# A change to a kernel

A Trainium2 kernel in raw Bass for eight cores. Each change is traced through the code before it is run; then its result is given, and at the end why.

## The inputs

From the reference program:

~~~python
kernel_name = 'mk_perceiver_d1_seqx_r4_0a1b65'
~~~

The reference program's inputs, by name, type and shape, before any split over the cores:

~~~text
x: float32 [8, 64, 256]
ctx_1024: float32 [8, 1601, 256]
L0_xattn_Wq: float32 [256, 256]
L0_xattn_Wk: float32 [256, 256]
L0_xattn_Wv: float32 [256, 256]
L0_xattn_gru_wih: float32 [768, 256]
L0_xattn_gru_whh: float32 [768, 256]
L0_xattn_gru_bih: float32 [768]
L0_xattn_gru_bhh: float32 [768]
L0_xattn_slot_norm_w: float32 [256]
L0_xattn_input_norm_w: float32 [256]
L0_attn_Wq: float32 [256, 1024]
L0_attn_Wkv: float32 [256, 2048]
L0_attn_Wout: float32 [1024, 256]
L0_attn_b_out: float32 [256]
L0_attn_pos_emb: float32 [64, 64]
L0_ffn_gate_w: float32 [256, 8]
L0_ffn_gate_up_w: float32 [8, 256, 1024]
L0_ffn_down_w: float32 [8, 512, 256]
~~~

## The kernel

This version passes the check below. Parts that the changes do not touch are left out, as marked.

~~~python
from contextlib import ExitStack
import numpy as np
import concourse.bass as bass
from concourse import mybir
ALU = mybir.AluOpType
ACT = mybir.ActivationFunctionType
AX_X = mybir.AxisListType.X
F32 = mybir.dt.float32
F16 = mybir.dt.float16
I16 = mybir.dt.int16
P = 128
WS = 64.0
MAGIC = 12582912.0
HIGH = ((0, 0), (1, 0))
LOW = ((0, 1),)
PASSES = HIGH + LOW
ITERS = 3
BITS = (32, 16, 8, 4, 2, 1)
def perceiver_program(nc, d, shapes):
    N, D, M, H, DH, E, F = shapes
    C = D // P
    MT = M // P + 1
    MR = MT - 1
    TAIL = M - MR * P
# ... lines 25 to 27 left out
    KC = H * DH // P
    TA = 512 // N
    FH = F // C
    ST = 2
    LATE = 4
    with ExitStack() as ctx:
        def sb(name, shape, dt=F32):
            return ctx.enter_context(nc.sbuf_tensor(name, shape, dt))
# ... lines 36 to 45 stand in the diff
        idle16 = sb("idle16", [P, 512], F16)
        x_in = sb("x_in", [P, P])
        x1 = sb("x1", [P, P])
        x1b = sb("x1b", [P, P])
# ... lines 50 to 60 left out
        X = arena1[:, 0:MT * C * (P + 1)].rearrange("p (t c n) -> p t c n", t=MT, c=C)
# ... lines 62 to 110 left out
        aqk32 = sb("aqk32", [P, 2, C, H * DH])
        aqk16 = sb("aqk16", [P, 2, 2, C, H * DH], F16)
        junk = aqk16[:].rearrange("p w a c n -> p (w a c n)")[:, 0:MT * D].rearrange("p (t n) -> p t n", t=MT)
        sq = aqk16[:].bitcast(F32).rearrange("p w a c n -> p (w a c n)")[:, MT * D // 2:][:, 0:ST * D].rearrange(
            "p (t c n) -> p t c n", t=ST, c=C)
# ... lines 116 to 124 stand in the diff
                   aqk16[:].bitcast(F32).rearrange("p w a c n -> p (w a c n)")]
        gu_late = [t[:, 0:GU].rearrange("p (c h g n) -> p c h g n", c=C, h=C, g=2) for t in flat_of]
        dn_late = [t[:, GU:GU + DN].rearrange("p (k c n) -> p k c n", k=F // P, c=C) for t in flat_of]
        gw = sb("gw", [P, C, E])
# ... lines 129 to 133 left out
        def over(words, dt=F32):
            nonlocal base
            part = arena2[:, base:base + words]
            base += words
            return part if dt == F32 else part.bitcast(dt)
        KN = KC * N
        xT16 = over(C * N, F16).rearrange("p (a n) -> p a n", a=2)
        xT32 = over(C * N)
        qT = over(KN).rearrange("p (t n) -> p t n", t=KC)
# ... lines 143 to 154 stand in the diff
        hsum = over(KC)
        x3T = over(C * N)
        lg8 = over(E)
        eq = over(E)
        pick = over(2 * E).rearrange("p (r e) -> p r e", r=2)
        top = over(8)
        share = over(E)
        th = over(2 * FH).rearrange("p (k n) -> p k n", k=2)
        sg = over(2 * FH).rearrange("p (k n) -> p k n", k=2)
        hid = over(2 * FH).rearrange("p (k n) -> p k n", k=2)
        hidT = over(2 * C * P).rearrange("p (k c n) -> p k c n", k=2, c=C)
        in_x, in_const, in_wqk, in_cols, in_iw, in_wv, in_wih, in_whh = (
            sem(n) for n in ("in_x", "in_const", "in_wqk", "in_cols", "in_iw", "in_wv", "in_wih", "in_whh"))
        in_X = [sem(f"in_X{k}") for k in range(3)]
        in_aqk, in_av, in_wo, in_pos, in_bo, in_gw = (
            sem(n) for n in ("in_aqk", "in_av", "in_wo", "in_pos", "in_bo", "in_gw"))
        in_ex = [sem(f"in_ex{e}") for e in range(E)]
        stored = sem("stored")
        names = """pool_made tail_clear ident16_done ln_agg ln_sums ln_var_done ln_r_done ln_done ln_turned
            A_full A_scaled A_hi A_lo ih_full ih_hi ih_lo hh_hi hh_lo b_lo iw_scaled
            idle_made XT_full XT_hi XT_lo ssq_act sq_done ssq_dve ssq_eps rinv_ready rms_done aw_scaled aw_hi aw_lo
            h_ready h16_hi h16_lo hsq_done ms_full ms_read hr_ready diag_done rb_full rb_ready
            q_full q_hi q_lo sc_full rr_done rr_late sc_read peaked shifted shift_done exp_done summed inverted weighed
# ... lines 178 to 184 stand in the diff
        (pool_made, tail_clear, ident16_done, ln_agg, ln_sums, ln_var_done, ln_r_done, ln_done, ln_turned,
         A_full, A_scaled, A_hi, A_lo, ih_full, ih_hi, ih_lo, hh_hi, hh_lo, b_lo, iw_scaled,
         idle_made, XT_full, XT_hi, XT_lo, ssq_act, sq_done, ssq_dve, ssq_eps, rinv_ready, rms_done, aw_scaled, aw_hi, aw_lo,
         h_ready, h16_hi, h16_lo, hsq_done, ms_full, ms_read, hr_ready, diag_done, rb_full, rb_ready,
         q_full, q_hi, q_lo, sc_full, rr_done, rr_late, sc_read, peaked, shifted, shift_done, exp_done, summed, inverted,
# ... lines 190 to 196 stand in the diff
        SC = bank[:, 0:2, :].rearrange("p b n -> p (b n)")[:, 0:MT * N].rearrange("p (t n) -> p t n", n=N)
        U = bank[:, 2, 0:P + 1]
        R, Z = bank[:, 3, 0:C * N], bank[:, 5, 0:C * N]
        NX, NH = bank[:, 4, 0:C * N], bank[:, 4, C * N:2 * C * N]
        T, Q = bank[:, 6, 0:P], bank[:, 6, P:P + C * N]
# ... lines 202 to 212 stand in the diff
        OUT = bank[:, 5, 0:P]
        SPREAD_AT = 4
        halves = ((0, TA), (TA, MT))
        parts = ((0, TA // 2), (TA // 2, TA), (TA, MT))
# ... lines 217 to 219 left out
        XTP = [bank[:, 3 + g % 3, 0:C * (t1 - t0) * P].rearrange("p (c n) -> p c n", c=C)
               for g, (t0, t1) in enumerate(pairs)]
        block = ctx.enter_context(nc.Block())
        @block.sync
        def _(sp):
            sp.dma_start(x_in[:], d["x"]).then_inc(in_x, 16)
            sp.dma_start(const[:], d["const"]).then_inc(in_const, 16)
            for k, (t0, t1) in enumerate(loads):
                sp.dma_start(X[:, t0:t1, :, 0:P], d["ctx_main"][:, t0:t1]).then_inc(in_X[k], 16)
            sp.wait_ge(tail_clear, 1)
            sp.dma_start(X[0:TAIL, MR, :, 0:P], d["ctx_tail"]).then_inc(in_X[2], 16)
            sp.dma_start(at["wv"], d["wv"]).then_inc(in_wv, 16)
            sp.dma_start(at["wihT"], d["wihT"]).then_inc(in_wih, 16)
# ... lines 233 to 239 stand in the diff
            sp.dma_start(wo[:], d["wo"]).then_inc(in_wo, 16)
            for e in range(E):
                if e == LATE:
                    sp.wait_ge(aw_lo, 2 * C)
# ... lines 244 to 250 stand in the diff
            sp.dma_start(d["out"], y_out[:]).then_inc(stored, 16)
            sp.wait_ge(stored, 16)
        @block.gpsimd
        def _(pool):
# ... lines 255 to 261 left out
            pool.memset(one_row[:], 1.0).then_inc(pool_made, 1)
            pool.memset(reset[:], 1.0).then_inc(pool_made, 1)
            pool.wait_ge(pool_made, 4)
            pool.memset(reset[:, :, 0:1], 0.0).then_inc(pool_made, 1)
# ... lines 266 to 269 left out
            def low_weights(k):
                w, c = divmod(k, C)
                pool.wait_ge(aw_hi, k + 1)
                pool.tensor_tensor(aqk16[:, w, 1, c], aqk32[:, w, c], aqk16[:, w, 0, c],
                                   ALU.subtract).then_inc(aw_lo, 1)
# ... lines 275 to 279 left out
            for c in range(C):
                pool.wait_ge(A_hi, c + 1)
                pool.tensor_tensor(A16[:, 1, c], A32[:, c], A16[:, 0, c], ALU.subtract).then_inc(A_lo, 1)
# ... lines 283 to 285 left out
            for s in range(ITERS):
# ... lines 287 to 293 left out
                pool.wait_ge(rb_ready, s + 1)
                pool.tensor_tensor(rr[:, t0:t1], rinv[:, t0:t1].unsqueeze(2).broadcast_to([P, t1 - t0, N]),
                                   rb[:].unsqueeze(1).broadcast_to([P, t1 - t0, N]), ALU.mult).then_inc(rr_late, 1)
                if s:
# ... lines 298 to 308 stand in the diff
            act.dma_start(at["wqk"], d["wqk"]).then_inc(in_wqk, 16)
            act.dma_start(iw_row[:], d["iw_row"].broadcast_to([P, D])).then_inc(in_iw, 16)
            act.dma_start(cols[:], d["cols"]).then_inc(in_cols, 16)
            def high_context(g):
                t0, t1 = pairs[g]
                act.wait_ge(XT_full, g + 1)
                act.activation(XT16[:, 0, :, t0 * P:t1 * P], XTP[g], ACT.Copy).then_inc(XT_hi, 1)
            def square_rows(t0, t1):
                for t in range(t0, t1):
                    ins = act.activation(junk[:, t].rearrange("p (c n) -> p c n", c=C), X[:, t, :, 0:P], ACT.Square,
                                         accum_out=ms[:, t:t + 1])
                ins.then_inc(ssq_act, 1)
            act.wait_ge(in_X[0], 16)
            square_rows(0, TA // 2)
            for c in range(C):
                act.wait_ge(A_scaled, c + 1)
                act.activation(A16[:, 0, c], A32[:, c], ACT.Copy).then_inc(A_hi, 1)
            def high_hh(c):
                act.wait_ge(in_whh, 16)
                act.activation(whh16[:, 0, c], whhT[:, c], ACT.Copy, scale=WS).then_inc(hh_hi, 1)
            def high_ih(c):
# ... lines 330 to 332 left out
                act.activation(wih16[:, 0, c, 512:G], FOLD[c][1], ACT.Copy,
                               scale=iw_ws[:, c:c + 1]).then_inc(ih_hi, 1)
            def square_state(s):
                act.wait_ge(h_ready, s + 1)
                act.activation(hsq[:], h32[:, s], ACT.Square, scale=float(D) ** -0.5).then_inc(hsq_done, 1)
            def high_query(s):
                act.wait_ge(q_full, s + 1)
                act.activation(q16[:, 0], Q, ACT.Copy, scale=1.0 / WS).then_inc(q_hi, 1)
            def take_rb(s):
                act.wait_ge(rb_full, s + 1)
                act.activation(rb[:], RB, ACT.Copy).then_inc(rb_ready, 1)
            def scale_weights(k):
                w, c = divmod(k, C)
                act.wait_ge(in_aqk, 16)
                act.activation(aqk32[:, w, c], aqk32[:, w, c], ACT.Copy, scale=WS).then_inc(aw_scaled, 1)
                act.wait_ge(aw_scaled, k + 1)
                act.activation(aqk16[:, w, 0, c], aqk32[:, w, c], ACT.Copy).then_inc(aw_hi, 1)
            for s in range(ITERS):
# ... lines 351 to 368 left out
                for k in range(2):
                    t0, t1 = parts[k]
                    act.wait_ge(shifted, 2 * s + k + 1)
                    act.activation(e32[:, t0:t1], e32[:, t0:t1], ACT.Exp,
                                   scale=float(D) ** -0.5).then_inc(exp_done, 1)
                act.wait_ge(shift_done, s + 1)
                for t in range(*parts[2]):
                    ins = act.activation(e32[:, t], e32[:, t], ACT.Exp, scale=float(D) ** -0.5,
                                         bias=shift[:, t:t + 1], accum_out=sm[:, t:t + 1])
                ins.then_inc(exp_done, 1)
# ... lines 379 to 386 left out
                act.activation(u16[:, 0], T, ACT.Copy).then_inc(u_hi, 1)
                act.wait_ge(r_full, s + 1)
                act.activation(rz[:, 0:C], R.rearrange("p (c n) -> p c n", n=N), ACT.Tanh,
                               scale=0.5 / WS).then_inc(r_tanh, 1)
                act.wait_ge(z_full, s + 1)
                act.activation(rz[:, C:2 * C], Z.rearrange("p (c n) -> p c n", n=N), ACT.Tanh,
                               scale=0.5 / WS).then_inc(z_tanh, 1)
                act.wait_ge(n_sum, s + 1)
# ... lines 395 to 431 stand in the diff
                act.wait_ge(hT_full, e + 1)
                act.activation(hidT[:, e % 2].rearrange("p c n -> p (c n)"), HT[e % 2], ACT.Copy).then_inc(hT_done, 1)
            for e in range(E):
# ... lines 435 to 437 left out
                act.activation(th[:, e % 2], UP[e % UPS][:, 0:FH], ACT.Tanh, scale=0.5).then_inc(th_done, 1)
                if e == 0:
                    act.wait_ge(e2_in, 1)
                    act.activation(top[:, 3:4], top[:, 2:3], ACT.Exp).then_inc(e2_out, 1)
# ... lines 442 to 446 left out
        def _(pe):
            def split(out, stat, mov, first, last, passes=PASSES):
                todo = [(c, a, b) for a, b in passes for c in range(C)]
                for i, (c, a, b) in enumerate(todo):
                    ins = pe.matmul(out, stat(a, c), mov(b, c), start=(first and i == 0),
                                    stop=(last and i == len(todo) - 1))
                return ins
            def idle(b, n):
                for _ in range(n):
                    pe.matmul(bank[:, b, :], idle16[:, 0:P], idle16[:], start=True, stop=True)
# ... lines 457 to 459 left out
            def ln_turn(n):
                pe.wait_ge(ln_done, n + 1)
                pe.transpose(T, xn[:], ident).then_inc(ln_turned, 1)
# ... lines 463 to 545 left out
            def gates_of_update(s):
                def share(out, g0, passes, last):
                    for g in range(C):
                        col = (g0 + g) * P
                        ins = split(out[:, g * N:(g + 1) * N], lambda a, c: wih16[:, a, c, col:col + P],
# ... lines 551 to 572 left out
            for s in range(ITERS):
# ... lines 574 to 602 left out
                pe.transpose(T, upd[:], ident).then_inc(uT_full, 1)
# ... lines 604 to 606 left out
                else:
                    idle(0, 2)
                gates_of_update(s)
                idle(0, 6)
            pe.wait_ge(h_ready, ITERS + 1)
            pe.transpose(T, h32[:, ITERS], ident).then_inc(h_turned, 1)
            idle(0, 4)
            ln_means(1)
            idle(0, 7)
            ln_turn(1)
            idle(0, 3)
# ... lines 618 to 628 stand in the diff
                for r in range(2):
# ... lines 630 to 677 stand in the diff
            ln_turn(2)
            idle(0, 2)
            def up(e):
# ... lines 681 to 702 left out
            pe.wait_ge(x3T_done, 1)
# ... lines 704 to 708 left out
            last.then_inc(logits_full, 1)
# ... lines 710 to 719 left out
        def _(dve):
            steps = [0]
            def link(ins):
                steps[0] += 1
                ins.then_inc(step, 1)
# ... lines 725 to 728 left out
            def ln_apply(n, src):
# ... lines 730 to 733 left out
                dve.scalar_tensor_tensor(ln_var[:, n:n + 1], ln_md[:, n, 0:1], ln_md[:, n, 0:1], ln_ve[:, n:n + 1],
                                         ALU.mult, ALU.add).then_inc(ln_var_done, 1)
# ... lines 736 to 741 left out
            dve.tensor_copy(ident16[:], ident).then_inc(ident16_done, 1)
            ln_apply(0, x_in[:])
            dve.wait_ge(in_iw, 16)
            dve.tensor_scalar(iw_row[:], iw_row[:], WS, None, ALU.mult).then_inc(iw_scaled, 1)
# ... lines 746 to 753 left out
            dve.tensor_scalar(h_ws[:], T, WS, None, ALU.mult).then_inc(h_ws_done, 1)
# ... lines 755 to 757 left out
            dve.tensor_tensor(h16[:, 0, 1].rearrange("p c n -> p (c n)"), h32[:, 0],
                              h16[:, 0, 0].rearrange("p c n -> p (c n)"), ALU.subtract).then_inc(h16_lo, 1)
            def state_scale_start(s):
                dve.wait_ge(ms_full, s + 1)
                dve.tensor_scalar(hms[0:N], HMS, 1e-6, None, ALU.add).then_inc(ms_read, 1)
            def state_scale_end(s):
                dve.wait_ge(hr_ready, s + 1)
                dve.tensor_scalar(diag[0:N], ident[0:N, 0:N], hr[0:N], None, ALU.mult).then_inc(diag_done, 1)
            def low_query(s):
                dve.wait_ge(q_hi, s + 1)
                dve.scalar_tensor_tensor(q16[:, 1], Q, 1.0 / WS, q16[:, 0], ALU.mult, ALU.subtract).then_inc(q_lo, 1)
            def bc(t):
                return t.unsqueeze(2).broadcast_to([P, t.shape[1], N])
            def row_rms():
                for c in range(C):
                    dve.tensor_tensor(X[:, 0:MR, c, P], ms_eps[:, 0:MR], rinv[:, 0:MR], ALU.mult)
                    ins = dve.tensor_tensor(X[0:TAIL, MR, c, P:P + 1], ms_eps[0:TAIL, MR:MT], rinv[0:TAIL, MR:MT],
                                            ALU.mult)
                ins.then_inc(rms_done, 1)
# ... lines 777 to 782 left out
            def softmax(s):
                first, middle, last = parts
# ... lines 785 to 787 left out
                def peak(n, part):
                    t0, t1 = part
                    dve.wait_ge(sc_read, 3 * s + n + 1)
                    dve.reduce_max(mx[:, t0:t1], e32[:, t0:t1], AX_X).then_inc(peaked, 1)
                def shift_down(n, part):
                    t0, t1 = part
                    dve.wait_ge(peaked, 3 * s + n + 1)
                    dve.tensor_tensor(e32[:, t0:t1], e32[:, t0:t1], bc(mx[:, t0:t1]), ALU.subtract).then_inc(shifted, 1)
# ... lines 796 to 846 left out
            def take_update(s):
# ... lines 848 to 851 left out
                dve.tensor_tensor(u16[:, 1], T, u16[:, 0], ALU.subtract).then_inc(u_lo, 1)
            def new_state(s):
# ... lines 854 to 857 left out
                dve.scalar_tensor_tensor(cand[:], g1[:], 0.5, NX, ALU.mult, ALU.add).then_inc(n_sum, 1)
# ... lines 859 to 863 left out
                dve.scalar_tensor_tensor(h32[:, s + 1], zh[:], 0.5, mix[:], ALU.mult, ALU.add).then_inc(h_ready, 1)
                if s + 1 < ITERS:
                    flat = "p c n -> p (c n)"
                    dve.scalar_tensor_tensor(h16[:, s + 1, 0].rearrange(flat), zh[:], 0.5, mix[:], ALU.mult,
                                             ALU.add).then_inc(h16_hi, 1)
                    dve.wait_ge(h_ready, s + 2)
                    dve.wait_ge(h16_hi, s + 2)
                    dve.tensor_tensor(h16[:, s + 1, 1].rearrange(flat), h32[:, s + 1],
                                      h16[:, s + 1, 0].rearrange(flat), ALU.subtract).then_inc(h16_lo, 1)
            def biases():
# ... lines 874 to 878 left out
                dve.scalar_tensor_tensor(bias16[:, 1], bias32[:], WS, bias16[:, 0], ALU.mult, ALU.subtract).then_inc(b_lo, 1)
                dve.tensor_scalar(iw_ws[:], cols[:, C:2 * C], WS, None, ALU.mult).then_inc(iw_scaled, 1)
            def low_state_weights(c):
                dve.wait_ge(hh_hi, c + 1)
                dve.scalar_tensor_tensor(whh16[:, 1, c], whhT[:, c], WS, whh16[:, 0, c], ALU.mult,
                                         ALU.subtract).then_inc(hh_lo, 1)
            def low_context(g):
                t0, t1 = pairs[g]
                dve.wait_ge(XT_hi, g + 1)
                dve.tensor_tensor(XT16[:, 1, :, t0 * P:t1 * P], XTP[g], XT16[:, 0, :, t0 * P:t1 * P],
                                  ALU.subtract).then_inc(XT_lo, 1)
            def row_scale(k):
# ... lines 891 to 894 left out
                dve.tensor_scalar(ms_eps[:, t0:t1], ms[:, t0:t1], 1.0 / D, 1e-6, ALU.mult, ALU.add).then_inc(ssq_eps, 1)
            for s in range(ITERS):
# ... lines 897 to 904 left out
                if s == 0:
                    low_context(EARLY)
                    dve.wait_ge(sq_done, ST)
                    dve.reduce_sum(ms[:, MT - ST:MT], sq[:, 0:ST].rearrange("p t c n -> p t (c n)"),
                                   AX_X).then_inc(ssq_dve, 1)
# ... lines 910 to 919 left out
                if s == 0:
                    for c in range(C):
# ... lines 922 to 924 left out
                        dve.scalar_tensor_tensor(wih16[:, 1, c, 512:G], FOLD[c][1], iw_ws[:, c:c + 1],
                                                 wih16[:, 0, c, 512:G], ALU.mult, ALU.subtract).then_inc(ih_lo, 1)
# ... lines 927 to 931 left out
            link(dve.tensor_tensor(x1[:], x_in[:], T, ALU.add))
            ln_statistics(1, x1[:])
            dve.wait_ge(in_bo, 16 * C)
            dve.tensor_tensor(x1b[:], x1[:], bo[:], ALU.add).then_inc(x1b_done, 1)
            ln_apply(1, x1[:])
# ... lines 937 to 947 stand in the diff
                if half_steps[g]:
                    dve.wait_ge(half_step[g], half_steps[g])
                half_steps[g] += 1
                op(g).then_inc(half_step[g], 1)
# ... lines 952 to 1042 stand in the diff
            ln_statistics(2, x2[:])
            ln_apply(2, x2[:])
            dve.wait_ge(logits_full, 1)
            link(dve.tensor_copy(lg8, bank[:, 6, 128:128 + E]))
            for r in range(2):
                link(dve.reduce_max(top[:, r:r + 1], lg8, AX_X))
                link(dve.scalar_tensor_tensor(eq, lg8, top[:, r:r + 1], rank, ALU.is_equal, ALU.mult))
                link(dve.reduce_max(top[:, 2:3], eq, AX_X))
                link(dve.tensor_scalar(pick[:, r], rank, top[:, 2:3], None, ALU.is_equal))
                if r == 0:
                    link(dve.scalar_tensor_tensor(lg8, pick[:, r], -3e38, lg8, ALU.mult, ALU.add))
            dve.tensor_tensor(top[:, 2:3], top[:, 1:2], top[:, 0:1], ALU.subtract).then_inc(e2_in, 1)
# ... lines 1055 to 1059 left out
            dve.wait_ge(e2_out, 1)
# ... lines 1061 to 1073 left out
            dve.wait_ge(down_done, E)
            dve.tensor_tensor(y_out[:], x2[:], OUT, ALU.add).then_inc(y_done, 1)
def kernel(x, ctx_1024, L0_xattn_Wq, L0_xattn_Wk, L0_xattn_Wv, L0_xattn_gru_wih, L0_xattn_gru_whh, L0_xattn_gru_bih,
# ... lines 1077 to 1080 left out
    B, N, D = x.shape
    M = ctx_1024.shape[1]
    DH = L0_attn_pos_emb.shape[0]
    HD = L0_attn_Wq.shape[1]
    H = HD // DH
    E, F = L0_ffn_gate_up_w.shape[0], L0_ffn_down_w.shape[1]
    C, MR, KC, FH = D // P, M // P, HD // P, F // (D // P)
    def lay(a):
        return np.ascontiguousarray(a)
    def rows(a):
        a = np.asarray(a)
        return lay(a.reshape(-1, P, a.shape[-1]).transpose(1, 0, 2))
    def column(v):
        return np.asarray(v).reshape(-1, P).T
    token = np.arange(P) % N
    same = (token[:, None] == token[None, :]).astype(np.float32)
# ... lines 1097 to 1103 stand in the diff
    shared = {
        "const": lay(const),
        "wqk": lay(np.stack([rows(L0_xattn_Wq), rows(L0_xattn_Wk)], axis=1).reshape(P, -1)),
        "wv": rows(L0_xattn_Wv).reshape(P, -1),
        "wihT": rows(np.asarray(L0_xattn_gru_wih).T).reshape(P, -1),
        "whhT": rows(np.asarray(L0_xattn_gru_whh).T).reshape(P, -1),
        "cols": lay(np.concatenate([column(v) for v in (L0_xattn_slot_norm_w, L0_xattn_input_norm_w,
                                                        L0_xattn_gru_bih, L0_xattn_gru_bhh)], axis=1)),
        "iw_row": lay(np.asarray(L0_xattn_input_norm_w).reshape(1, D)),
        "aqk": lay(np.stack([rows(L0_attn_Wq), rows(wkv[:, :HD])], axis=1)),
# ... lines 1114 to 1138 left out
~~~

## The check

Each version is built for the chip and then run in the instruction-level simulator with its race detector on. The run must end, and the outputs must be finite and agree with the reference within bounds. A version can fail by a data race, a semaphore race, a deadlock, NaN or inf, wrong values, a read of memory that it has not written, or a refusal by the build. The simulator fills memory that was never written with NaN and refuses most reads of bytes that still belong to an earlier tile.

## Change 1, to the kernel above

~~~diff
--- before.py
+++ after.py
@@ -36,10 +36,10 @@
         def sem(name):
             return ctx.enter_context(nc.semaphore(name))
         bank = ctx.enter_context(nc.psum_tensor("bank", [P, 8, 512], F32))
-        const = sb("const", [P, 2 * P + N + E])
+        const = sb("const", [P, 2 * P + N + 1 + E])
         ident, avg = (const[:, i * P:(i + 1) * P] for i in range(2))
-        vpos = const[:, 2 * P:2 * P + N]
-        rank = const[:, 2 * P + N:]
+        vpos = const[:, 2 * P:2 * P + N + 1]
+        rank = const[:, 2 * P + N + 1:]
         ident16 = sb("ident16", [P, P], F16)
         ones = sb("ones", [P, P])
         minus_half = sb("minus_half", [P, 16])
@@ -116,9 +116,10 @@
         av = sb("av", [P, C, 2, H * DH // 2])
         wo = sb("wo", [P, KC, C, P])
         bo = sb("bo", [P, P])
-        kp = sb("kp", [P, KC, 2, N])
+        kT = sb("kT", [P, KC, N])
+        pos_tab = sb("pos_tab", [P, N])
         reset = sb("reset", [P, KC, N])
-        one_row = sb("one_row", [P, KC, N])
+        one_row = sb("one_row", [P, KC, N + 1])
         gu_early = sb("gu_early", [P, LATE, C, C, 2, FH])
         dn_early = sb("dn_early", [P, LATE, F // P, C, P])
         flat_of = [aqk32[:].rearrange("p w c n -> p (w c n)"), arena1[:], arena1[:, GU + DN:],
@@ -143,12 +144,15 @@
         v32 = over(H * DH // 2)
         gate = over(KN).rearrange("p (t n) -> p t n", t=KC)
         pos = over(KN).rearrange("p (t n) -> p t n", t=KC)
-        fl = over(KN).rearrange("p (t n) -> p t n", t=KC)
+        N1 = N + 1
+        KN1 = KC * N1
+        fl = over(KN1).rearrange("p (t n) -> p t n", t=KC)
         fr = over(KN).rearrange("p (t n) -> p t n", t=KC)
         lg = over(KN).rearrange("p (t n) -> p t n", t=KC)
-        shift16 = over(KN // 2, I16).rearrange("p (t n) -> p t n", t=KC)
-        mask = over(len(BITS) * KN // 2, I16).rearrange("p (b t n) -> p b t n", b=len(BITS), t=KC)
-        tab = over(2 * 2 * KN).rearrange("p (a k t n) -> p a k t n", a=2, k=2, t=KC)
+        shift16 = over(KN1 // 2, I16).rearrange("p (t n) -> p t n", t=KC)
+        mask = over(len(BITS) * KN1 // 2, I16).rearrange("p (b t n) -> p b t n", b=len(BITS), t=KC)
+        tab = over(2 * KN1).rearrange("p (a t n) -> p a t n", a=2, t=KC)
+        ends = over(2 * KN).rearrange("p (k t n) -> p k t n", k=2, t=KC)
         aT = over(KN).rearrange("p (u n) -> p u n", u=KC // 2)
         oT = over(KN).rearrange("p (r u n) -> p r u n", r=2, u=KC // 2)
         hmax = over(KC)
@@ -178,7 +182,8 @@
             a_done h_ws_done U_full upd_done uT_full u_hi u_lo
             r_full n_full z_full r_tanh z_tanh n_sum n_tanh
             h_turned x1b_done x_split_hi x_split_lo xT32_done q_proj k_proj v_proj q_taken k_taken v_taken
-            sim_full gate_tanh tab0_made tab1_made moved picked logit_done p_exp p_done aT_full aT_done
+            sim_full gate_tanh gate_made pads_made tab_made moved picked ends_made slope_done cope_added
+            logit_done p_exp p_done aT_full aT_done
             o_full o_done y_full x3T_done logits_full e2_in e2_out
             up_full th_done sg_done hid_done hT_full hT_done down_done y_done mask_made step""".split()
         S = {n: sem(n) for n in names}
@@ -190,7 +195,8 @@
          weighed, a_done, h_ws_done, U_full, upd_done, uT_full, u_hi, u_lo,
          r_full, n_full, z_full, r_tanh, z_tanh, n_sum, n_tanh,
          h_turned, x1b_done, x_split_hi, x_split_lo, xT32_done, q_proj, k_proj, v_proj, q_taken, k_taken,
-         v_taken, sim_full, gate_tanh, tab0_made, tab1_made, moved, picked, logit_done, p_exp, p_done, aT_full,
+         v_taken, sim_full, gate_tanh, gate_made, pads_made, tab_made, moved, picked, ends_made, slope_done, cope_added,
+         logit_done, p_exp, p_done, aT_full,
          aT_done, o_full, o_done, y_full, x3T_done, logits_full, e2_in, e2_out,
          up_full, th_done, sg_done, hid_done, hT_full, hT_done, down_done, y_done, mask_made, step) = (S[n] for n in names)
         half_step = [sem(f"half_step{g}") for g in range(2)]
@@ -202,11 +208,16 @@
         FOLD = ((bank[:, 6, :], bank[:, 7, 512 - (G - 512):]), (bank[:, 4, :], bank[:, 5, 0:G - 512]))
         LN = bank[:, 7, 0:2]
         HMS, RB = bank[0:N, 7, 8:9], bank[:, 7, 64:64 + N]
-        QP, KP, VP = bank[:, 0, :], bank[:, 1, :], bank[:, 2, :]
-        SE = bank[:, 3:5, :].rearrange("p b (t k n) -> p (b t) k n", k=2, n=N)
-        AT = [bank[:, 5 + g, 0:2 * P] for g in range(2)]
-        O = bank[:, 0:2, :]
-        Y = bank[:, 2, 0:P]
+        HT4 = KC // 2
+        HN = HT4 * N
+        hv = [slice(g * HT4, (g + 1) * HT4) for g in range(2)]
+        QP, KP = ([bank[:, 2 * w + g, 0:HN] for g in range(2)] for w in range(2))
+        SIM = [bank[:, 4 + g, 0:HN].rearrange("p (t n) -> p t n", n=N) for g in range(2)]
+        EP = [bank[:, 6 + g, 0:HN].rearrange("p (t n) -> p t n", n=N) for g in range(2)]
+        VP = bank[:, 0, :]
+        AT = [bank[:, 2 + g, 0:2 * P] for g in range(2)]
+        O = [[bank[:, b, 0:HN // 2] for b in pair] for pair in ((0, 1), (5, 6))]
+        Y = bank[:, 4, 0:P]
         UPS = 3
         UP = [bank[:, k, :] for k in range(UPS)]
         HT = [bank[:, 3 + k, 0:C * P] for k in range(2)]
@@ -233,7 +244,7 @@
             sp.dma_start(at["whhT"], d["whhT"]).then_inc(in_whh, 16)
             sp.dma_start(aqk32[:], d["aqk"]).then_inc(in_aqk, 16)
             sp.dma_start(av[:], d["av"]).then_inc(in_av, 16)
-            sp.dma_start(kp[:, :, 1, :], d["pos"].unsqueeze(1).broadcast_to([P, KC, N])).then_inc(in_pos, 16)
+            sp.dma_start(pos_tab[:], d["pos"]).then_inc(in_pos, 16)
             for h in range(C):
                 sp.dma_start(bo[h * N:(h + 1) * N, :], d["bo"][h].broadcast_to([N, P])).then_inc(in_bo, 16)
             sp.dma_start(gw[:], d["gw"]).then_inc(in_gw, 16)
@@ -244,7 +255,7 @@
                 elif e == LATE + 1:
                     sp.wait_ge(h_ready, ITERS + 1)
                 elif e == LATE + 3:
-                    sp.wait_ge(k_proj, 1)
+                    sp.wait_ge(k_proj, 2)
                 sp.dma_start(gu_of(e), d["gu"][e]).then_inc(in_ex[e], 16)
                 sp.dma_start(dn_of(e), d["dn"][e]).then_inc(in_ex[e], 16)
             sp.wait_ge(y_done, 1)
@@ -298,11 +309,6 @@
                     for k in range((s - 1) * C, s * C):
                         low_weights(k)
             ln_scale(1)
-            for g in range(2):
-                hs = slice(g * KC // 2, (g + 1) * KC // 2)
-                pool.wait_ge(tab0_made, g + 1)
-                pool.tensor_tensor(tab[:, 0, 1, hs, 0:N - 1], tab[:, 0, 0, hs, 1:N], tab[:, 0, 0, hs, 0:N - 1],
-                                   ALU.subtract).then_inc(tab1_made, 1)
             ln_scale(2)
         @block.scalar
         def _(act):
@@ -395,37 +401,55 @@
                 act.activation(new[:], cand[:], ACT.Tanh, scale=1.0 / WS).then_inc(n_tanh, 1)
             act.wait_ge(ln_turned, 2)
             act.activation(xT16[:, 0], T, ACT.Copy).then_inc(x_split_hi, 1)
-            act.wait_ge(q_proj, 1)
-            act.activation(qT.rearrange("p t n -> p (t n)"), QP, ACT.Copy, scale=1.0 / WS).then_inc(q_taken, 1)
-            HT4 = KC // 2
             for g in range(2):
-                hs = slice(g * HT4, (g + 1) * HT4)
-                act.wait_ge(sim_full, 1)
-                act.activation(gate[:, hs], SE[:, hs, 0], ACT.Tanh, scale=0.5 * DH ** -0.5).then_inc(gate_tanh, 1)
+                act.wait_ge(q_proj, g + 1)
+                act.activation(qT[:, hv[g]], QP[g].rearrange("p (t n) -> p t n", n=N), ACT.Copy,
+                               scale=1.0 / WS).then_inc(q_taken, 1)
+            def half_gates(g):
+                act.wait_ge(sim_full, g + 1)
+                act.activation(gate[:, hv[g]], SIM[g], ACT.Tanh, scale=0.5).then_inc(gate_tanh, 1)
+            def both_tables(g):
+                act.activation(tab[:, 0, hv[g], 0:N], EP[g], ACT.Copy)
+                act.activation(tab[:, 1, hv[g], 0:N], EP[g], ACT.Copy).then_inc(tab_made, 1)
+            half_gates(0)
+            both_tables(0)
+            half_gates(1)
+            act.wait_ge(gate_tanh, 2)
+            act.activation(gate[:, hv[1]], gate[:, hv[1]], ACT.Copy, bias=0.5, scale=0.5).then_inc(gate_made, 1)
+            both_tables(1)
+            def move(g, i):
+                cur, first = i % 2, BITS[i]
+                act.wait_ge(picked, 2 * i + g + 1)
+                act.activation(tab[:, 1 - cur, hv[g], first:], tab[:, cur, hv[g], first:], ACT.Copy).then_inc(moved, 1)
             for g in range(2):
-                hs = slice(g * HT4, (g + 1) * HT4)
-                act.activation(tab[:, 0, 0, hs], SE[:, hs, 1], ACT.Copy).then_inc(tab0_made, 1)
+                move(g, 0)
             act.wait_ge(v_proj, 1)
             act.activation(v32, VP, ACT.Copy).then_inc(v_taken, 1)
-            def move(g, i):
-                cur = i % 2
-                hs = slice(g * HT4, (g + 1) * HT4)
-                act.wait_ge(picked, 2 * i + g + 1)
-                act.activation(tab[:, 1 - cur, :, hs], tab[:, cur, :, hs], ACT.Copy).then_inc(moved, 1)
-            for i in range(len(BITS) - 2):
+            for i in range(1, len(BITS) - 2):
                 for g in range(2):
                     move(g, i)
+            for g in range(2):
+                act.wait_ge(picked, 2 * (len(BITS) - 2) + g + 1)
+                for k in range(2):
+                    ins = act.activation(ends[:, k, hv[g]], tab[:, 0, hv[g], k:k + N], ACT.Copy)
+                ins.then_inc(ends_made, 1)
             act.wait_ge(logit_done, 1)
             for t in range(HT4):
-                ins = act.activation(lg[:, t], lg[:, t], ACT.Exp, bias=hmax[:, t:t + 1], accum_out=hsum[:, t:t + 1])
+                ins = act.activation(lg[:, t], SIM[0][:, t], ACT.Exp, bias=hmax[:, t:t + 1], accum_out=hsum[:, t:t + 1])
             ins.then_inc(p_exp, 1)
             act.wait_ge(logit_done, 2)
             act.activation(lg[:, HT4:], lg[:, HT4:], ACT.Exp).then_inc(p_exp, 1)
-            for g in range(2):
+            def take_turned(g):
                 act.wait_ge(aT_full, g + 1)
                 act.activation(aT[:, 2 * g:2 * g + 2], AT[g].rearrange("p (u n) -> p u n", u=2), ACT.Copy).then_inc(aT_done, 1)
-            act.wait_ge(o_full, 1)
-            act.activation(oT[:, 0].rearrange("p u n -> p (u n)"), O[:, 0, 0:KN // 2], ACT.Copy).then_inc(o_done, 1)
+            def take_heads(g):
+                act.wait_ge(o_full, g + 1)
+                act.activation(oT[:, 0, 2 * g:2 * g + 2], O[g][0].rearrange("p (u n) -> p u n", n=N),
+                               ACT.Copy).then_inc(o_done, 1)
+            take_turned(0)
+            take_turned(1)
+            take_heads(0)
+            take_heads(1)
             act.wait_ge(ln_turned, 3)
             act.activation(x3T, T, ACT.Copy).then_inc(x3T_done, 1)
             def take_hidden(e):
@@ -618,11 +642,27 @@
             pe.wait_ge(x_split_hi, 1)
             pe.wait_ge(x_split_lo, 1)
             pe.wait_ge(aw_lo, 2 * C)
-            for w, out, done in ((0, QP, q_proj), (1, KP, k_proj)):
-                for t in range(KC):
-                    last = split(out[:, t * N:(t + 1) * N], lambda a, c: aqk16[:, w, a, c, t * P:(t + 1) * P],
-                                 lambda b, c: xT16[:, b, c * N:(c + 1) * N], t == 0, t == KC - 1)
+            def project(w, out, g, done):
+                for i, t in enumerate(range(g * HT4, (g + 1) * HT4)):
+                    last = split(out[g][:, i * N:(i + 1) * N], lambda a, c: aqk16[:, w, a, c, t * P:(t + 1) * P],
+                                 lambda b, c: xT16[:, b, c * N:(c + 1) * N], i == 0, i == HT4 - 1)
                 last.then_inc(done, 1)
+            def sims(g):
+                pe.wait_ge(q_taken, g + 1)
+                pe.wait_ge(k_taken, g + 1)
+                for r0 in range(2):
+                    for i in range(HT4):
+                        t = g * HT4 + i
+                        for out, r, mov in ((SIM[g], r0, kT[:, t]), (EP[g], 1 - r0, pos_tab[:])):
+                            rows = slice(r * DH, (r + 1) * DH)
+                            last = pe.matmul(out[rows, i], qT[rows, t], mov[rows], start=(i == 0), stop=(i == HT4 - 1))
+                last.then_inc(sim_full, 1)
+            project(0, QP, 0, q_proj)
+            project(1, KP, 0, k_proj)
+            project(0, QP, 1, q_proj)
+            pe.wait_ge(in_pos, 16)
+            sims(0)
+            project(1, KP, 1, k_proj)
             pe.wait_ge(xT32_done, 1)
             pe.wait_ge(in_av, 16)
             def values(c):
@@ -630,48 +670,61 @@
                     last = pe.matmul(VP[r * N:(r + 1) * N], xT32[:, c * N:(c + 1) * N], av[:, c, r], start=(c == 0),
                                      stop=(c == C - 1))
                 return last
+            sims(1)
             values(0)
-            pe.wait_ge(q_taken, 1)
-            pe.wait_ge(k_taken, 1)
-            pe.wait_ge(in_pos, 16)
-            for i in range(KC):
-                for r in range(2):
-                    t = (i + r * KC // 2) % KC
-                    rows = slice(r * DH, (r + 1) * DH)
-                    last = pe.matmul(SE[rows, t], qT[rows, t], kp[rows, t], start=True, stop=True)
-            last.then_inc(sim_full, 1)
             values(C - 1).then_inc(v_proj, 1)
-            pe.wait_ge(v_taken, 1)
-            pe.wait_ge(picked, 8)
-            idle(2, 11)
+            pe.wait_ge(picked, 7)
+            idle(7, 8)
+            def add_value(g):
+                pe.wait_ge(picked, 2 * (len(BITS) - 1) + g + 1)
+                pe.matmul(SIM[g].rearrange("p t n -> p (t n)"), ident,
+                          ends[:, 0, hv[g]].rearrange("p t n -> p (t n)"), start=False, stop=False,
+                          skip_group_check=True)
+            def add_slope(g):
+                pe.wait_ge(slope_done, g + 1)
+                pe.matmul(SIM[g].rearrange("p t n -> p (t n)"), ident, fr[:, hv[g]].rearrange("p t n -> p (t n)"),
+                          start=False, stop=True, skip_group_check=True).then_inc(cope_added, 1)
+            add_value(0)
+            add_value(1)
+            add_slope(0)
+            add_slope(1)
+            idle(7, 3)
             pe.wait_ge(logit_done, 2)
-            idle(2, 2)
+            idle(7, 2)
             pe.wait_ge(p_exp, 1)
-            idle(2, 3)
-            for g in range(2):
+            idle(7, 2)
+            def turn_heads(g):
                 pe.wait_ge(p_done, g + 1)
                 for u in (2 * g, 2 * g + 1):
                     last = pe.transpose(AT[g][:, (u % 2) * P:(u % 2 + 1) * P],
                                         lg[:, 2 * u:2 * u + 2].rearrange("p t n -> p (t n)"), ident)
                 last.then_inc(aT_full, 1)
-                idle(2, 2)
+            def attend_heads(g):
                 pe.wait_ge(aT_done, g + 1)
-                for u in (2 * g, 2 * g + 1):
+                for u in range(2):
                     for h in range(2):
                         for r in range(2):
                             rows, out = slice(r * N, (r + 1) * N), slice(h * DH, (h + 1) * DH)
-                            last = pe.matmul(O[out, r, u * N:(u + 1) * N],
-                                             v32[rows, (u * 2 + h) * DH:(u * 2 + h + 1) * DH],
-                                             aT[rows, u, h * N:(h + 1) * N], start=True, stop=True)
-            last.then_inc(o_full, 1)
-            idle(2, 3)
+                            first = ((2 * g + u) * 2 + h) * DH
+                            last = pe.matmul(O[g][r][out, u * N:(u + 1) * N], v32[rows, first:first + DH],
+                                             aT[rows, 2 * g + u, h * N:(h + 1) * N], start=True, stop=True)
+                last.then_inc(o_full, 1)
+            def merge_heads(g):
+                pe.wait_ge(o_done, 2 * (g + 1))
+                for t in range(g * HT4, (g + 1) * HT4):
+                    for c in range(C):
+                        last = pe.matmul(Y[c * N:(c + 1) * N], oT[:, t % 2, t // 2], wo[:, t, c], start=(t == 0),
+                                         stop=(t == KC - 1))
+                return last
+            pe.wait_ge(v_taken, 1)
+            turn_heads(0)
+            idle(7, 1)
+            turn_heads(1)
+            attend_heads(0)
+            attend_heads(1)
             pe.wait_ge(in_wo, 16)
-            pe.wait_ge(o_done, 2)
-            for t in range(KC):
-                for c in range(C):
-                    last = pe.matmul(Y[c * N:(c + 1) * N], oT[:, t % 2, t // 2], wo[:, t, c], start=(t == 0),
-                                     stop=(t == KC - 1))
-            last.then_inc(y_full, 1)
+            merge_heads(0)
+            merge_heads(1).then_inc(y_full, 1)
             idle(0, 4)
             ln_means(2)
             idle(0, 7)
@@ -937,11 +990,14 @@
             dve.wait_ge(x_split_hi, 1)
             dve.tensor_tensor(xT16[:, 1], T, xT16[:, 0], ALU.subtract).then_inc(x_split_lo, 1)
             dve.tensor_copy(xT32, T).then_inc(xT32_done, 1)
-            dve.wait_ge(k_proj, 1)
-            dve.tensor_scalar(kp[:, :, 0, :], KP.rearrange("p (t n) -> p t n", n=N), 1.0 / WS, None,
-                              ALU.mult).then_inc(k_taken, 1)
-            HT4 = KC // 2
-            hv = [slice(g * HT4, (g + 1) * HT4) for g in range(2)]
+            for g in range(2):
+                dve.wait_ge(k_proj, g + 1)
+                dve.tensor_scalar(kT[:, hv[g]], KP[g].rearrange("p (t n) -> p t n", n=N), DH ** -0.5 / WS, None,
+                                  ALU.mult).then_inc(k_taken, 1)
+                if g == 0:
+                    dve.memset(fl[:, :, 0:1], MAGIC).then_inc(pads_made, 1)
+                    dve.memset(fl[:, :, N:N1], MAGIC + N).then_inc(pads_made, 1)
+                    dve.memset(tab[:, :, :, N:N1], 0.0).then_inc(pads_made, 1)
             flat = lambda t: t.rearrange("p t n -> p (t n)")
             half_steps = [0, 0]
             def half(g, op):
@@ -952,91 +1008,103 @@
             def both(op):
                 for g in range(2):
                     half(g, op)
-            def set_masks(*which):
-                for i in which:
-                    dve.tensor_scalar(mask[:, i], shift16[:], BITS[i], None, ALU.bitwise_and).then_inc(mask_made, 1)
-            def gates(g):
-                dve.wait_ge(gate_tanh, g + 1)
-                return dve.tensor_scalar(gate[:, hv[g]], gate[:, hv[g]], 0.5, 0.5, ALU.mult, ALU.add)
+            def set_mask(i):
+                for g in range(2):
+                    dve.wait_ge(half_step[g], half_steps[g])
+                dve.tensor_scalar(mask[:, i], shift16[:], BITS[i], None, ALU.bitwise_and).then_inc(mask_made, 1)
+            def running_gates(g):
+                return dve.tensor_tensor_scan(flat(pos[:, hv[g]]), flat(reset[:, hv[g]]), flat(gate[:, hv[g]]), 0.0,
+                                              ALU.mult, ALU.add)
+            def capped(g):
+                return dve.tensor_scalar(pos[:, hv[g], N - 1:N], pos[:, hv[g], N - 1:N], float(N - 1), None, ALU.min)
+            def floors(g):
+                return dve.tensor_scalar(fl[:, hv[g], 1:N], pos[:, hv[g], 1:N], -0.5, MAGIC, ALU.add, ALU.add)
+            def single_steps(g):
+                return dve.tensor_tensor_scan(flat(fl[:, hv[g]]), flat(one_row[:, hv[g]]), flat(fl[:, hv[g]]), MAGIC,
+                                              ALU.add, ALU.min)
+            def shifts(g):
+                return dve.scalar_tensor_tensor(shift16[:, hv[g]], fl[:, hv[g]], -1.0,
+                                                vpos.unsqueeze(1).broadcast_to([P, HT4, N1]), ALU.mult, ALU.add)
+            def fractions(g):
+                return dve.scalar_tensor_tensor(fr[:, hv[g]], fl[:, hv[g], 0:N], -MAGIC, pos[:, hv[g]], ALU.add,
+                                                ALU.subtract)
             dve.wait_ge(pool_made, 5)
-            dve.memset(tab[:, 0, 1, :, N - 1:N], 0.0)
-            both(gates)
-            both(lambda g: dve.tensor_tensor_scan(flat(pos[:, hv[g]]), flat(reset[:, hv[g]]), flat(gate[:, hv[g]]), 0.0,
-                                                  ALU.mult, ALU.add))
-            both(lambda g: dve.tensor_scalar(pos[:, hv[g]], pos[:, hv[g]], float(N - 1), None, ALU.min))
-            both(lambda g: dve.tensor_scalar(fl[:, hv[g]], pos[:, hv[g]], -0.5, MAGIC, ALU.add, ALU.add))
-            both(lambda g: dve.memset(fl[:, hv[g], 0:1], MAGIC))
-            both(lambda g: dve.tensor_tensor_scan(flat(fl[:, hv[g]]), flat(one_row[:, hv[g]]), flat(fl[:, hv[g]]), MAGIC,
-                                                  ALU.add, ALU.min))
-            both(lambda g: dve.scalar_tensor_tensor(shift16[:, hv[g]], fl[:, hv[g]], -1.0,
-                                                    vpos.unsqueeze(1).broadcast_to([P, HT4, N]), ALU.mult, ALU.add))
+            dve.wait_ge(pads_made, 3)
+            dve.wait_ge(gate_tanh, 1)
+            half(0, lambda g: dve.tensor_scalar(gate[:, hv[g]], gate[:, hv[g]], 0.5, 0.5, ALU.mult, ALU.add))
+            half(0, running_gates)
+            half(0, capped)
+            half(0, floors)
+            dve.wait_ge(gate_made, 1)
+            half(1, running_gates)
+            half(1, capped)
+            half(0, single_steps)
+            half(1, floors)
+            half(0, shifts)
+            half(1, single_steps)
+            half(1, shifts)
+            set_mask(0)
+            set_mask(1)
+            def shift_pick(i, g):
+                cur, bit = i % 2, BITS[i]
+                w = N1 - bit
+                dve.wait_ge(mask_made, i + 1)
+                if i:
+                    dve.wait_ge(moved, 2 * (i - 1) + g + 1)
+                    dve.wait_ge(picked, 2 * (i - 1) + g + 1)
+                    source = tab[:, 1 - cur, hv[g], 0:w]
+                else:
+                    dve.wait_ge(tab_made, g + 1)
+                    source = EP[g][:, :, 0:w]
+                dve.copy_predicated(tab[:, cur, hv[g], bit:], mask[:, i, hv[g], bit:], source).then_inc(picked, 1)
+            def pick_ends(g):
+                i, from_ = len(BITS) - 1, tab[:, 0, hv[g], 0:N - 1]
+                dve.wait_ge(mask_made, i + 1)
+                dve.wait_ge(ends_made, g + 1)
+                for k in range(2):
+                    ins = dve.copy_predicated(ends[:, k, hv[g], 1:], mask[:, i, hv[g], 1:N], tab[:, 0, hv[g], k:k + N - 1])
+                ins.then_inc(picked, 1)
+            for g in range(2):
+                shift_pick(0, g)
+            half(0, fractions)
+            half(1, fractions)
+            for i in range(1, len(BITS) - 1):
+                set_mask(i + 1)
+                for g in range(2):
+                    shift_pick(i, g)
+            end = 2 * (len(BITS) - 1)
+            def rise(g):
+                dve.wait_ge(picked, end + g + 1)
+                return dve.tensor_tensor(gate[:, hv[g]], ends[:, 0, hv[g]], ends[:, 1, hv[g]], ALU.subtract)
+            def slope(g):
+                return dve.tensor_tensor(fr[:, hv[g]], fr[:, hv[g]], gate[:, hv[g]], ALU.mult)
+            def largest(g):
+                dve.wait_ge(cope_added, g + 1)
+                return dve.reduce_max(hmax[:, hv[g]], SIM[g], AX_X)
+            pick_ends(0)
+            pick_ends(1)
+            half(0, rise)
+            half(1, rise)
             for g in range(2):
                 dve.wait_ge(half_step[g], half_steps[g])
-            set_masks(0, 1)
-            dve.wait_ge(tab1_made, 2)
-            dve.wait_ge(mask_made, 2)
-            def shifted_pick(cur, new_, i, g, v0, v1):
-                w, bit = v1 - v0, BITS[i]
-                m = mask[:, i, hv[g], v0:v1].unsqueeze(1).broadcast_to([P, 2, HT4, w])
-                return dve.copy_predicated(tab[:, new_, :, hv[g], v0:v1], m, tab[:, cur, :, hv[g], v0 - bit:v1 - bit])
-            both(lambda g: shifted_pick(0, 0, 0, g, N // 2, N))
-            for v0 in (48, 32):
-                both(lambda g: shifted_pick(0, 0, 1, g, v0, v0 + 16))
-            for g in range(2):
-                dve.wait_ge(half_step[g], half_steps[g])
-                shifted_pick(0, 0, 1, g, 16, 32).then_inc(picked, 1)
-            def last_picks(i, g):
-                n = 2 * (i - 2) + g + 1
-                dve.wait_ge(mask_made, i + 1)
-                dve.wait_ge(picked, n)
-                dve.wait_ge(moved, n)
-                shifted_pick(i % 2, 1 - i % 2, i, g, BITS[i], N).then_inc(picked, 1)
-            for i in range(2, len(BITS)):
-                set_masks(i)
-                if i == 2:
-                    both(lambda g: dve.scalar_tensor_tensor(fr[:, hv[g]], fl[:, hv[g]], -MAGIC, pos[:, hv[g]], ALU.add,
-                                                            ALU.subtract))
-                if i < len(BITS) - 1:
-                    for g in range(2):
-                        last_picks(i, g)
-            end = len(BITS) % 2
-            value, diff = tab[:, end, 0], tab[:, end, 1]
-            def part(g):
-                return dve.tensor_tensor(diff[:, hv[g]], fr[:, hv[g]], diff[:, hv[g]], ALU.mult)
-            def between(g):
-                return dve.tensor_tensor(value[:, hv[g]], value[:, hv[g]], diff[:, hv[g]], ALU.subtract)
-            def logits(g):
-                return dve.scalar_tensor_tensor(lg[:, hv[g]], SE[:, hv[g], 0], DH ** -0.5, value[:, hv[g]], ALU.mult,
-                                                ALU.add)
-            def largest(g):
-                return dve.reduce_max(hmax[:, hv[g]], lg[:, hv[g]], AX_X)
-            picks = 2 * (len(BITS) - 1)
-            last_picks(len(BITS) - 1, 0)
-            dve.wait_ge(picked, picks - 1)
-            half(0, part)
-            last_picks(len(BITS) - 1, 1)
-            half(0, between)
-            dve.wait_ge(picked, picks)
-            half(1, part)
-            half(0, logits)
-            half(1, between)
+                slope(g).then_inc(slope_done, 1)
             half(0, largest)
-            half(1, logits)
             dve.wait_ge(half_step[0], half_steps[0])
             dve.tensor_scalar(hmax[:, hv[0]], hmax[:, hv[0]], -1.0, None, ALU.mult).then_inc(logit_done, 1)
             half(1, largest)
             def spread_heads(t, g):
                 return t[:, hv[g]].unsqueeze(2).broadcast_to([P, HT4, N])
             dve.wait_ge(half_step[1], half_steps[1])
-            dve.tensor_tensor(lg[:, hv[1]], lg[:, hv[1]], spread_heads(hmax, 1), ALU.subtract).then_inc(logit_done, 1)
+            dve.tensor_tensor(lg[:, hv[1]], SIM[1], spread_heads(hmax, 1), ALU.subtract).then_inc(logit_done, 1)
             for g in range(2):
                 dve.wait_ge(p_exp, g + 1)
                 if g == 1:
                     link(dve.reduce_sum(hsum[:, hv[g]], lg[:, hv[g]], AX_X))
                 link(dve.reciprocal(hsum[:, hv[g]], hsum[:, hv[g]]))
                 dve.tensor_tensor(lg[:, hv[g]], lg[:, hv[g]], spread_heads(hsum, g), ALU.mult).then_inc(p_done, 1)
-            dve.wait_ge(o_full, 1)
-            dve.tensor_copy(oT[:, 1].rearrange("p u n -> p (u n)"), O[:, 1, 0:KN // 2]).then_inc(o_done, 1)
+            for g in range(2):
+                dve.wait_ge(o_full, g + 1)
+                dve.tensor_copy(oT[:, 1, 2 * g:2 * g + 2], O[g][1].rearrange("p (u n) -> p u n", n=N)).then_inc(o_done, 1)
             dve.wait_ge(y_full, 1)
             dve.wait_ge(x1b_done, 1)
             link(dve.tensor_tensor(x2[:], x1b[:], Y, ALU.add))
@@ -1097,7 +1165,7 @@
     eye = np.eye(P, dtype=np.float32)
     const = np.concatenate([
         eye, same / 2,
-        np.broadcast_to(np.float32(MAGIC) + np.arange(N, dtype=np.float32), (P, N)),
+        np.broadcast_to(np.float32(MAGIC) + np.arange(N + 1, dtype=np.float32), (P, N + 1)),
         np.broadcast_to(np.float32(E) - np.arange(E, dtype=np.float32), (P, E))], axis=1).astype(np.float32)
     wkv = np.asarray(L0_attn_Wkv)
     values = wkv[:, HD:].reshape(D, KC // 2, 2, P).transpose(0, 2, 1, 3).reshape(D, HD)
~~~

### Trace

1. Hunks, in order.
 - `const` and `vpos` gain one column, and `rank` starts one column later.
 - `kp` becomes `kT` plus `pos_tab`; `one_row` becomes N+1 wide.
 - `fl`, `shift16` and `mask` become N+1 wide, `tab` is reshaped, and `ends` is new.
 - Semaphores: `tab0_made` and `tab1_made` go; `gate_made`, `pads_made`, `tab_made`, `ends_made`, `slope_done` and `cope_added` come.
 - PSUM: QP is in banks 0,1; KP 2,3; SIM 4,5; EP 6,7; VP 0; AT 2,3; O (0,1) and (5,6); Y 4.
 - SP loads `pos_tab`, and expert LATE+3 waits `k_proj` 2. Pool loses its difference table.
 - ACT takes q, gates, tables, moves, ends, exps and heads by halves.
 - PE projects by halves, runs `sims`, adds value and slope into SIM, and attends and merges by halves.
 - DVE has a new position chain, picks and head copies. Host `const` gains one column.

2. Sizes. QP was one 512-column bank of KC*N, and `C * N` equals P. The layout fits N=64, DH=64, KC=8, C=2, so HT4=4, HN=256 and N1=65. Device `const` is 2P+65+E; the host concatenates 128+128+65+E. These agree.

3. Arena growth: `fl` +8 words, `shift16` +4, `mask` +24, `tab` plus `ends` 1040+1024 against 2048, or +16. That is 52 words. The arena2 size line is left out, so the total cannot be formed.

4. Is bank 6 overwritten while T is still read? `sims(0)` writes EP[0] in columns that overlap T, before `pe.wait_ge(xT32_done, 1)`. It does wait `k_taken` 1, which comes from a DVE operation behind both T reads. The Trainium skill's VectorE page says the next operation starts only after the pipe empties, and ACT's read of T precedes its `q_taken`. Closed.

5. Accumulation bits in `project`: start only at i=0, c=0. Later t columns find clear bits and overwrite, then add. In `sims`, r0=0 starts SIM on partitions 0-63 and EP on 64-127; r0=1 does the converse. By the skill's PSUM page, `first_mm` clears a bank only on the quadrants written, so the halves do not disturb each other. In `sims`, row tiles 0 and 64 also never write the same bank and quadrant.

6. `add_value` and `add_slope` use start=False on SIM banks 4 and 5. `idle(7, ...)` clears only bank 7, so SIM bits remain set and the sums add. Has EP[1] been read before `idle(7, 8)`? `picked` 7 is i=3, g=0, after both i=0 picks, and those follow `tab_made`. Yes.

7. Picks. i=0: w=33, source EP[g][0:33], destination tab[0][32:65], also 33. Move 0 copies tab[0][32:] to tab[1]. i=1: w=49, reads tab[0], writes tab[1], after `moved` g+1. i=4: cur=0, waits `moved` 7+g; ACT runs moves 0 to 3, eight increments. `ends` waits `picked` 9+g, then `pick_ends` waits `ends_made`, giving `picked` 11 and 12. PE's `add_value` waits 11 and 12. The counts match.

8. Does `ends[:,1]` hold the upper table entry? Single stepping makes a shift s at n become s or s+1 at n+1. For even s, tab[n+1] has used the high bits of s and gives E[n+1-s]. For odd s the pick takes tab[n], which is E[n-(s-1)], the same entry. Column 64 has a zero pad and its own `vpos`. The slope is (fl-pos)(E0-E1), the right sign. Capping only the last column suffices because a sum of n+1 gates stays below n+1.

9. Pads: fl columns 0 and 64 and tab column 64 are written before `pads_made` 3; `floors` covers 1:64. `gate` half 1 is made by ACT after `gate_tanh` 2 and read after `gate_made` 1. `set_mask` waits both halves. No unwritten read appears.

10. Scale: `kT` carries DH^-0.5/WS, so Tanh scale 0.5 is equivalent to the old one. Exp of half 0 reads SIM[0] after `logit_done` 1, behind `cope_added` 1. SP's wait for `k_proj` 2 covers the last aqk16 read, since `project(0, QP, 1)` is issued earlier.

11. Bank reuse. AT 2,3 follow `k_taken` 2. O[0] in banks 0,1 follows `v_taken` and `q_taken` 2. O[1] in banks 5,6 follows p_done 2, through `aT_done` 2. Y in bank 4 follows the exp of half 0. No collision appears.

12. Now `o_done`. ACT: `take_heads(0)` waits `o_full` 1 and increments; `take_heads(1)` waits `o_full` 2 and increments. DVE: for g in 0,1 it waits `o_full` g+1, copies `O[g][1]`, and increments the same semaphore. Total 4. PE's `merge_heads(0)` waits `o_done` >= 2; `merge_heads(1)` waits 4.

13. Can the 2 be ACT's two increments? PE issues `attend_heads(0)`, `attend_heads(1)`, the `in_wo` wait, then `merge_heads(0)`. So `o_full` reaches 2 without any head copy being awaited. ACT may finish g=0 and g=1 while DVE has not finished its g=0 copy; nothing makes ACT wait for DVE here. Then `o_done` is 2 with `oT[:, 1, 0:2]` not yet written. `merge_heads(0)` reads `oT[:, t % 2, t // 2]`, at t=1 exactly `oT[:, 1, 0]`.

14. Could another edge close this? Between the first `o_full` increment and `merge_heads(0)` PE's only other waits are `aT_done` 2, which ACT increments ahead of its head copies, and `in_wo`, a DMA. DVE's earlier `p_done` increments precede its copies and say nothing about them. The former code waited for 2 out of a total of 2, which named both engines. Now 2 of 4 can be met by ACT+ACT, ACT+DVE or DVE+DVE. It stays open.

15. Remaining waits: `merge_heads(1)` needs all 4, which is sound. `tab_made`, `ends_made`, `slope_done`, `cope_added`, `picked` and `moved` each have one incrementing engine. No wait cycle appears: q and k takes need only projections, `slope_done` comes before DVE waits `cope_added`, and the moves do not wait on v.

16. Weighing: arithmetic, banks and counts hold. The fault is the wait for 2 on `o_done`, fed by two unordered engines for both halves. Timing may well give the right values, but a detector that checks which increments can meet a wait should report it. The same gap leaves the `oT` read unordered with DVE's write, so a data race report is second. Forecast: a semaphore race on `o_done`.

Verdict before the run: it fails with a semaphore race (chance of passing: 12 in 100).

### Result

The version failed with a semaphore race.

~~~text
SemaphoreRace: DVE (I-1976) increments semaphore 224:o_done from 2 to 3 and is not ordered after PE (I-1355)'s wait for it >= 2, which can be met by Activation (I-333) (incremented it to 2) and also by this update: on hardware the wait may pass after either.
~~~

## Trying a fix

Steps 12 to 14 found this. PE (I-1355) is `merge_heads(0)`'s wait for 2; Activation (I-333) can supply the second count, while DVE (I-1976) takes `o_done` from 2 to 3 unordered. Each engine's head copies need their own semaphore, and each merge must wait for both.

~~~diff
--- before.py
+++ after.py
@@ -185,5 +185,5 @@
             sim_full gate_tanh gate_made pads_made tab_made moved picked ends_made slope_done cope_added
             logit_done p_exp p_done aT_full aT_done
-            o_full o_done y_full x3T_done logits_full e2_in e2_out
+            o_full o_done o_odd_done y_full x3T_done logits_full e2_in e2_out
             up_full th_done sg_done hid_done hT_full hT_done down_done y_done mask_made step""".split()
         S = {n: sem(n) for n in names}
@@ -198,5 +198,5 @@
          v_taken, sim_full, gate_tanh, gate_made, pads_made, tab_made, moved, picked, ends_made, slope_done, cope_added,
          logit_done, p_exp, p_done, aT_full,
-         aT_done, o_full, o_done, y_full, x3T_done, logits_full, e2_in, e2_out,
+         aT_done, o_full, o_done, o_odd_done, y_full, x3T_done, logits_full, e2_in, e2_out,
          up_full, th_done, sg_done, hid_done, hT_full, hT_done, down_done, y_done, mask_made, step) = (S[n] for n in names)
         half_step = [sem(f"half_step{g}") for g in range(2)]
@@ -711,5 +711,6 @@
                 last.then_inc(o_full, 1)
             def merge_heads(g):
-                pe.wait_ge(o_done, 2 * (g + 1))
+                pe.wait_ge(o_done, g + 1)
+                pe.wait_ge(o_odd_done, g + 1)
                 for t in range(g * HT4, (g + 1) * HT4):
                     for c in range(C):
@@ -1105,5 +1106,5 @@
             for g in range(2):
                 dve.wait_ge(o_full, g + 1)
-                dve.tensor_copy(oT[:, 1, 2 * g:2 * g + 2], O[g][1].rearrange("p (u n) -> p u n", n=N)).then_inc(o_done, 1)
+                dve.tensor_copy(oT[:, 1, 2 * g:2 * g + 2], O[g][1].rearrange("p (u n) -> p u n", n=N)).then_inc(o_odd_done, 1)
             dve.wait_ge(y_full, 1)
             dve.wait_ge(x1b_done, 1)
~~~

Each semaphore then has one incrementing engine and a total of 2, so count g + 1 names that engine's copy of half g. A second increment follows the first in its queue. Both merges therefore see both slices of `oT`. The patch adds one semaphore, with `o_done` at 224 and the limit at 256, and keeps names and tuple in the same order. The remaining risk is a later race or wrong values hidden so far. Chance of passing: 88 in 100.

The patched version passed the check.

The patched version passed the check, though not run on a chip. It cures the fault: each count now belongs to one engine, and each merge waits for both. It adds no order beyond the two copies that the merge reads, and takes one more semaphore. "Each engine's head copies need their own semaphore" is too narrow: one semaphore per half, shared by both engines, would also name both copies.

## Why change 1 failed

The deciding rule comes from how the race detector treats a wait for at least a count. An increment that the wait did not count is safe when it is ordered after the wait, or after the increments that the wait counted. DVE's update was ordered after neither. Before the change the total was 2, so no increment was left over.

A chip would be exposed too: the code lets ACT+ACT release PE before DVE writes `oT[:, 1, 0:2]`, which `merge_heads(0)` reads at t = 1, and the skill's overview says engines synchronize only through semaphores. Wrong sums on a chip: not run.

The trace in hindsight. The forecast before the first run was right. Steps 12 to 14 decided it.

Step 15 is false in "the moves do not wait on v": ACT issues `act.wait_ge(v_proj, 1)` ahead of moves 1 to 3. Only the two trips of move 0 precede it. No cycle follows, since PE issues the values before its wait for `picked` 7.

Step 4 gives "the next operation starts only after the pipe empties" without the VectorE page's exception that an op not held starts earlier.

Step 2's sizes are inferred, and step 3's arena total rests on a left-out line. The passing run settles space and values in the simulator. It also shows no `oT` data race, the outcome ranked second, in the patched version.

To carry over. When one handoff from two engines is split into halves that share a counting semaphore, list every pair of increments that can meet the first half's wait. If one engine can supply both while the other's write is pending, the count does not prove that half is complete.
